# A change to a kernel

A Trainium2 kernel in Tile for eight cores. Each change is traced through the code before it is run; then its result is given, and at the end why.

## The reference

~~~python
import numpy as np
import jax
import jax.numpy as jnp
def _softmax(x, axis=-1):
    return jax.nn.softmax(x, axis=axis)
def _gelu(x):
    return jax.nn.gelu(x, approximate=True)
def _silu(x):
    return jax.nn.silu(x)
def _sigmoid(x):
    return jax.nn.sigmoid(x)
def _layernorm(x, axis=-1, eps=1e-05):
    m = jnp.mean(x, axis=axis, keepdims=True)
    v = jnp.var(x, axis=axis, keepdims=True)
    return (x - m) / jnp.sqrt(v + eps)
def _scatter_add(tgt, idx, src, axis=0):
    return tgt.at[idx].add(src)
def _segment_sum(src, seg, n):
    return jax.ops.segment_sum(src, seg, n)
kernel_name = 'mk_xattn_seq_d1_seqx_r2_879c67'
def setup_float32(seed: int=0):
    np.random.seed(seed)
    _w = jnp.asarray
    def _rec_inputs():
        import jax
        import jax.numpy as jnp
        _rk = jax.random.key(0)
        x = 7.22e-05 + 1 * jax.random.normal(jax.random.fold_in(_rk, 1), (32, 256, 1024), jnp.float32)
        _lenS = 256 - jax.random.randint(jax.random.fold_in(_rk, 7), (32,), 0, max(1, 256 // 4) + 1, jnp.int32)
        _lenS2 = 256 - jax.random.randint(jax.random.fold_in(_rk, 8), (32,), 0, max(1, 256 // 4) + 1, jnp.int32)
        _ctx_2048P = jax.random.normal(jax.random.fold_in(_rk, 11), (32, 16, 1024), jnp.float32)
        _ctx_2048c = jax.random.dirichlet(jax.random.fold_in(_rk, 511), 0.3 * jnp.ones((16,), jnp.float32), (32, 256))
        _ctx_2048t = jnp.einsum('bsk,bkd->bsd', _ctx_2048c, _ctx_2048P)
        _ctx_2048t = _ctx_2048t * jax.lax.rsqrt(jnp.mean(jnp.square(_ctx_2048t)) + 1e-12) * 0.953939
        ctx_2048 = 4.13588e-05 + 0.999923 * (_ctx_2048t + 0.3 * jax.random.normal(jax.random.fold_in(_rk, 611), (32, 256, 1024), jnp.float32))
        return (x, ctx_2048)
    x, ctx_2048 = _rec_inputs()
    def _L0_xattn_setup():
        import jax, jax.numpy as jnp
        import numpy as np
        B, C, N = (8, 256, 1024)
        key = jax.random.key(0)
        ks = jax.random.split(key, 7)
        s = 1.0 / np.sqrt(C)
        return {'x': jax.random.normal(ks[0], (B, C, N), dtype=jnp.float32), 'y': jax.random.normal(ks[1], (B, C, N), dtype=jnp.float32), 'w_qk': jax.random.normal(ks[2], (C, C), dtype=jnp.float32) * s, 'w_v': jax.random.normal(ks[3], (C, C), dtype=jnp.float32) * s, 'b_v': jax.random.normal(ks[4], (C,), dtype=jnp.float32) * s, 'w_t': jax.random.normal(ks[5], (C, C), dtype=jnp.float32) * s, 'b_t': jax.random.normal(ks[6], (C,), dtype=jnp.float32) * s}
    _L0_xattn_all = _L0_xattn_setup()
    _L0_xattn_in = {k: v for k, v in _L0_xattn_all.items() if k in ('w_qk', 'w_v', 'b_v', 'w_t', 'b_t')}
    del _L0_xattn_all
    return {'x': x, 'ctx_2048': ctx_2048, 'L0_xattn_w_qk': _L0_xattn_in['w_qk'], 'L0_xattn_w_v': _L0_xattn_in['w_v'], 'L0_xattn_b_v': _L0_xattn_in['b_v'], 'L0_xattn_w_t': _L0_xattn_in['w_t'], 'L0_xattn_b_t': _L0_xattn_in['b_t']}
def reference_float32(x, ctx_2048, L0_xattn_w_qk, L0_xattn_w_v, L0_xattn_b_v, L0_xattn_w_t, L0_xattn_b_t):
    import jax
    import jax.numpy as jnp
    def _L0_xattn_ref(x, y, w_qk, w_v, b_v, w_t, b_t):
        import jax, jax.numpy as jnp
        import numpy as np
        B, C, N = (8, 256, 1024)
        x_q = jnp.einsum('oc,bcn->bno', w_qk, y)
        x_k = jnp.einsum('oc,bcn->bon', w_qk, x)
        x_v = jnp.einsum('oc,bcn->bon', w_v, x) + b_v[None, :, None]
        energy = jnp.einsum('bnc,bcm->bnm', x_q, x_k)
        attention = jax.nn.softmax(energy, axis=-1)
        attention = attention / (1e-07 + attention.sum(axis=1, keepdims=True))
        x_r = jnp.einsum('bcn,bnm->bcm', x_v, attention)
        x_r = jax.nn.relu(jnp.einsum('oc,bcn->bon', w_t, x - x_r) + b_t[None, :, None])
        return x + x_r
    x = _L0_xattn_ref(x, ctx_2048, L0_xattn_w_qk, L0_xattn_w_v, L0_xattn_b_v, L0_xattn_w_t, L0_xattn_b_t)
    return x
_drawn_inputs = setup_float32
def setup_float32(seed=0):
    import zlib
    import numpy as np
    out = dict(_drawn_inputs(seed))
    spreads = {}
    factors = {}
    for name, (base, spread) in spreads.items():
        noise = np.random.default_rng([zlib.crc32(name.encode()), seed]).standard_normal(out[name].shape)
        drawn = base * np.exp(spread * noise) if base else spread * noise
        out[name] = jnp.asarray(drawn.astype(out[name].dtype))
    for name, factor in factors.items():
        out[name] = (out[name] * factor).astype(out[name].dtype)
    return out
def setup_inputs():
    return {k: jnp.asarray(v).astype(jnp.bfloat16) for k, v in setup_float32(0).items()}
def reference(**inputs):
    out = reference_float32(**{k: v.astype(jnp.float32) for k, v in inputs.items()})
    return jax.tree.map(lambda v: v.astype(jnp.bfloat16), out)
~~~

## The kernel

This version passes the check below.

~~~python
import concourse.bass as bass
from concourse import mybir
from concourse.libnrt import (
    PhysicalAddress,
    get_dma_mask_from_physical,
    logical_to_physical_core_id,
)
from concourse.masks import make_identity
BF = mybir.dt.bfloat16
F32 = mybir.dt.float32
ALU = mybir.AluOpType
ACTF = mybir.ActivationFunctionType
ENG = mybir.EngineType
AX = mybir.AxisListType
NB = 4
DRAM_B = 1
NQ = 4
QW = 256
VP = 264
N_ARMS = 128
N_WARM = 4
AHEAD = (9,)
BZ, BM = 6, 7
PARTS = (2, 3, 5, 6)
def input_shard_spec():
    s = (("core_a", "core_b", "hbm"), None, None)
    return {"x": s, "ctx_2048": s}
def _route(arm, r):
    base = arm.logical - arm.logical % 8
    me = logical_to_physical_core_id(arm.logical, arm.node_id_4, trn_type="TRN2")
    to = logical_to_physical_core_id(base + r, arm.node_id_4, trn_type="TRN2")
    pa = PhysicalAddress.from_phys(to, node_id=arm.node_id_4)
    return pa, get_dma_mask_from_physical(me, to)
def kernel(tc, ins, outs):
    nc = tc.nc
    x, y = ins["x"], ins["ctx_2048"]
    w_qk, w_v, b_v = ins["L0_xattn_w_qk"], ins["L0_xattn_w_v"], ins["L0_xattn_b_v"]
    w_t, b_t = ins["L0_xattn_w_t"], ins["L0_xattn_b_t"]
    out = outs[0]
    with (
        tc.tile_pool(name="const", bufs=1) as cp,
        tc.tile_pool(name="big", bufs=1) as bp,
        tc.tile_pool(name="kxp", bufs=2) as kxp,
        tc.tile_pool(name="ep", bufs=18) as ep,
        tc.tile_pool(name="vp", bufs=2) as vp,
        tc.tile_pool(name="zp", bufs=6) as zp,
        tc.tile_pool(name="st", bufs=8) as st,
        tc.tile_pool(name="ps", bufs=1, space=bass.MemoryType.PSUM) as ps,
        tc.tile_pool(name="dram", bufs=1, space=bass.MemoryType.DRAM) as dp,
    ):
        chunks = []
        for b in range(NB):
            for q in range(NQ):
                halves = b == NB - 1
                chunks += [(b, q, ot, 1) for ot in range(2)] if halves else [(b, q, 0, 2)]
        land, res = {}, {}
        for b, q, k0, nk in chunks:
            pool = dp if b < DRAM_B else bp
            land[b, q, k0] = pool.tile([128, 7, nk, QW], BF, name=f"land{b}_{q}_{k0}")
            res[b, q, k0] = bp.tile([128, nk, QW], BF, name=f"res{b}_{q}_{k0}")
        wqk = cp.tile([128, 2, 256], BF, name="wqk")
        wv = cp.tile([128, 2, 256], BF, name="wv")
        wt = cp.tile([128, 2, 256], BF, name="wt")
        bv = cp.tile([128, 2], BF, name="bv")
        btb = cp.tile([128, 256], BF, name="btb")
        xs = [bp.tile([128, 2, 1024], BF, name=f"xs{b}") for b in range(NB)]
        ys = [bp.tile([128, 2, 1024], BF, name=f"ys{b}") for b in range(NB)]
        xv = [x[b].rearrange("(k p) m -> p k m", p=128) for b in range(NB)]
        yv = [y[b].rearrange("(k p) m -> p k m", p=128) for b in range(NB)]
        nc.sync.dma_start(out=wqk[:], in_=w_qk.rearrange("(k p) c -> p k c", p=128))
        for h in range(2):
            nc.scalar.dma_start(out=xs[0][:, :, h * 512:(h + 1) * 512], in_=xv[0][:, :, h * 512:(h + 1) * 512])
        for h in range(2):
            nc.sync.dma_start(out=ys[0][:, :, h * 512:(h + 1) * 512], in_=yv[0][:, :, h * 512:(h + 1) * 512])
        for t, w in ((wt, w_t), (wv, w_v)):
            nc.sync.dma_start(out=t[:], in_=w.rearrange("(k p) c -> p k c", p=128))
        with nc.allow_non_contiguous_dma(reason="256 bias elements"):
            nc.sync.dma_start(out=bv[:], in_=b_v.rearrange("(k p) -> p k", p=128))
        nc.sync.dma_start(out=btb[:], in_=b_t.rearrange("(o c) -> o c", o=1).to_broadcast([128, 256]))
        for b in range(1, NB):
            nc.sync.dma_start(out=xs[b][:], in_=xv[b])
            nc.sync.dma_start(out=ys[b][:], in_=yv[b])
        ident = cp.tile([128, 128], BF, name="ident")
        make_identity(nc, ident[:])
        warm = cp.tile([128, 512], BF, name="warm")
        tiny = cp.tile([128, 1], F32, name="tiny")
        negI = cp.tile([128, 128], BF, name="negI")
        bvb = cp.tile([128, 2, 128], BF, name="bvb")
        for k in range(2):
            nc.gpsimd.tensor_copy(bvb[:, k], bv[:, k:k + 1].to_broadcast([128, 128]))
        G = cp.tile([128, 2, 256], BF, name="G")
        wtT = cp.tile([128, 2, 256], BF, name="wtT")
        UT = cp.tile([128, 2, 257], BF, name="UT")
        nc.gpsimd.memset(UT[:, :, 256:257], 0.0)
        eps_row = cp.tile([128, 257], F32, name="eps_row")
        cub = cp.tile([128, 256], F32, name="cub")
        kx, E, rs, rcs, vs, zt = {}, {}, {}, {}, {}, {}
        late = []
        def bank(k, w, dtype=F32):
            t = ps.tile([128, w], dtype, name=f"bank{k}", offset=k * 2048)
            return t[:]
        def halves(p):
            return p.rearrange("p (a c) -> p a c", a=2)
        def flush():
            for fn in late:
                fn()
            late.clear()
        def project_k(b, ct, h, p):
            for k in range(2):
                nc.tensor.matmul(p, lhsT=G[:, k, ct * 128:(ct + 1) * 128],
                                 rhs=xs[b][:, k, h * 512:(h + 1) * 512], start=k == 0, stop=k == 1)
        def energy(b, i, between=None):
            e = ps.tile([128, 1024], F32, name="e", offset=(8 * b + i) % 3 * 4096)
            for h in range(2):
                if h and between:
                    between()
                for k in range(2):
                    nc.tensor.matmul(e[:, h * 512:(h + 1) * 512], lhsT=ys[b][:, k, i * 128:(i + 1) * 128],
                                     rhs=kx[b, k, h][:], start=k == 0, stop=k == 1)
            return e
        def transpose_wt():
            tp = bank(BM, 512, BF).rearrange("p (a b c) -> p a b c", a=2, b=2)
            for k in range(2):
                for c in range(2):
                    nc.tensor.transpose(tp[:, c, k], wt[:, k, c * 128:(c + 1) * 128], ident[:])
            nc.scalar.copy(wtT[:], tp.rearrange("p a b c -> p a (b c)"))
        def softmax(b, i, e):
            nm = st.tile([128, 1], F32, name="nm")
            nc.vector.tensor_reduce(nm[:], e[:], axis=AX.X, op=ALU.max, negate=True)
            et = ep.tile([128, 1024], BF, name="E")
            s = st.tile([128, 1], F32, name="s")
            nc.scalar.activation(et[:], e[:], ACTF.Exp, bias=nm[:], accum_out=s[:])
            E[b, i] = et
            rs[b, i] = s
        def row_weight(b, i):
            if i == 0:
                vs[b] = vp.tile([128, 8, VP], BF, name="vs")
            r = st.tile([128, 1], F32, name="r")
            nc.vector.reciprocal(r[:], rs[b, i][:])
            with nc.allow_low_precision(reason="a matmul operand"):
                nc.vector.reciprocal(vs[b][:, i, 0:1], rs[b, i][:])
            rs[b, i] = r
        def project_v(b, i, p, on_dve=False):
            for k in range(2):
                nc.tensor.matmul(p, lhsT=xs[b][:, k, i * 128:(i + 1) * 128], rhs=UT[:, k, 0:p.shape[-1]],
                                 start=k == 0, stop=k == 1)
            p = p[:, 0:256]
            if on_dve:
                return lambda: nc.vector.tensor_scalar_mul(vs[b][:, i, 1:257], p, rs[b, i][:])
            return lambda: nc.scalar.activation(vs[b][:, i, 1:257], p, ACTF.Copy, scale=rs[b, i][:])
        def attend_bank(k, ot=None, copy=nc.scalar.copy):
            c0, c1 = (0, 257) if ot is None else (0, 129) if ot == 0 else (129, 257)
            z = bank(k, c1 - c0)
            copy(z, eps_row[:, c0:c1])
            return z
        def attend(b, i, z, ot=None, ns=range(8)):
            c0, c1 = (0, 257) if ot is None else (0, 129) if ot == 0 else (129, 257)
            for n in ns:
                nc.tensor.matmul(z, lhsT=E[b, n][:, i * 128:(i + 1) * 128], rhs=vs[b][:, n, c0:c1],
                                 start=False, stop=n == 7, skip_group_check=True)
            if ns[-1] < 7:
                return
            if ot != 1:
                rcs[b, i] = st.tile([128, 1], F32, name="rc")
                nc.vector.reciprocal(rcs[b, i][:], z[:, 0:1])
                z, c0 = z[:, 1:], 1
            t = zp.tile([128, c1 - c0], BF, name="zt" if ot is None else f"zt{ot}")
            nc.vector.scalar_tensor_tensor(out=t[:], in0=z, scalar=rcs[b, i][:], in1=cub[:, c0 - 1:c1 - 1],
                                           op0=ALU.mult, op1=ALU.add)
            for o in range(2):
                if ot is None:
                    zt[b, i, o] = t[:, o * 128:(o + 1) * 128]
                elif ot == o:
                    zt[b, i, o] = t[:]
        def relu_add(r, f, x_):
            nc.vector.scalar_tensor_tensor(out=r, in0=f, scalar=0.0, in1=x_, op0=ALU.max, op1=ALU.add)
        def project_t(b, f, ot, c0, w):
            for k in range(2):
                nc.tensor.matmul(f, lhsT=wtT[:, k, ot * 128:(ot + 1) * 128], rhs=xs[b][:, k, c0:c0 + w],
                                 start=k == 0, stop=False)
        def subtract_z(b, f, ot, i, stop):
            nc.tensor.matmul(f, lhsT=zt[b, i, ot], rhs=negI[:], start=False, stop=stop)
        def final(b, i0, n, k=BM):
            w = n * 128
            f = halves(bank(k, 2 * w))
            for ot in range(2):
                project_t(b, f[:, ot], ot, i0 * 128, w)
                for j in range(n):
                    subtract_z(b, f[:, ot, j * 128:(j + 1) * 128], ot, i0 + j, j == n - 1)
            q, c0 = i0 // 2, i0 % 2 * 128
            late.append(lambda: relu_add(res[b, q, 0][:, :, c0:c0 + w], f, xs[b][:, :, i0 * 128:i0 * 128 + w]))
        def final_row(b, q, ot, k):
            f = bank(k, QW)
            project_t(b, f, ot, q * QW, QW)
            for j in range(2):
                subtract_z(b, f[:, j * 128:(j + 1) * 128], ot, 2 * q + j, j == 1)
            late.append(lambda: relu_add(res[b, q, ot][:, 0], f, xs[b][:, ot, q * QW:(q + 1) * QW]))
        def project_k_part(b, part, k, evacuate):
            ct, h = part % 2, part // 2
            p = bank(k, 512)
            project_k(b, ct, h, p)
            kx[b, ct, h] = kxp.tile([128, 512], BF, name=f"kx{ct}{h}")
            return lambda: evacuate(kx[b, ct, h][:], p)
        with tc.manual_schedule(engines={ENG.PE, ENG.DVE, ENG.Activation}):
            nc.vector.memset(warm[:], 0.0)
            nc.vector.memset(eps_row[:, 0:1], 1e-7)
            nc.scalar.activation(tiny[:], warm[:, 0:1], ACTF.Exp)
            nc.vector.tensor_scalar_mul(negI[:], ident[:], -1.0)
            wp = bank(0, 512)
            for _ in range(N_WARM):
                nc.tensor.matmul(wp, lhsT=warm[:, 0:128], rhs=warm[:], start=True, stop=True)
            for ct, k_ in enumerate((BM, BZ)):
                g = bank(k_, 256)
                for k in range(2):
                    nc.tensor.matmul(g, lhsT=wqk[:, k, ct * 128:(ct + 1) * 128], rhs=wqk[:, k],
                                     start=k == 0, stop=k == 1)
                (nc.vector.tensor_copy if ct else nc.scalar.copy)(G[:, ct], g)
            for h in range(2):
                for ct in range(2):
                    project_k_part(0, 2 * h + ct, 2 + 2 * h + ct, nc.vector.tensor_copy if ct else nc.scalar.copy)()
            def free_bank(s):
                return (s + 1) % 3 * 2
            z9 = None
            for s in range(8 * NB - 8):
                b, i = divmod(s, 8)
                e = e_next if s in AHEAD else energy(b, i, transpose_wt if s == 0 else None)
                if s == 0:
                    u = halves(bank(BZ, 512))
                    for ct in range(2):
                        for k in range(2):
                            nc.tensor.matmul(u[:, ct], lhsT=wv[:, k, ct * 128:(ct + 1) * 128], rhs=wtT[:, k],
                                             start=k == 0, stop=k == 1)
                    nc.scalar.copy(UT[:, :, 0:256], u)
                flush()
                if b:
                    z = z9 if s == 9 else attend_bank(BZ, copy=nc.vector.tensor_copy if s == 8 else nc.scalar.copy)
                    if i == 0:
                        row_weight(b - 1, 7)
                if b and i == 0:
                    v = s - 1
                elif i > 1:
                    v = s - 2
                else:
                    v = None
                if v is not None:
                    project_v(v // 8, v % 8, bank(BM, 256))()
                elif b and i == 1:
                    project_k_part(b + 1, 0, BM, nc.scalar.copy)()
                if s == 8:
                    z9 = attend_bank(free_bank(9))
                if s + 1 in AHEAD:
                    e_next = energy(1, i + 1)
                softmax(b, i, e)
                if i:
                    row_weight(b, i - 1)
                if s == 4:
                    ub = bank(BZ, 256)
                    for k in range(2):
                        nc.tensor.matmul(ub, lhsT=bvb[:, k], rhs=wtT[:, k], start=k == 0, stop=k == 1)
                    nc.vector.tensor_tensor(out=cub[:], in0=ub, in1=btb[:], op=ALU.subtract)
                    nc.gpsimd.tensor_add(eps_row[:, 1:257], cub[:], btb[:])
                    nc.gpsimd.tensor_scalar_mul(eps_row[:, 1:257], eps_row[:, 1:257], -1e-7)
                if b:
                    attend(b - 1, i, z)
                if b == 0 and i in PARTS:
                    late.append(project_k_part(1, PARTS.index(i), BZ, nc.vector.tensor_copy))
                if b in (1, 2) and i in (1, 3, 5):
                    late.append(project_k_part(b + 1, (i + 1) // 2, BM, nc.vector.tensor_copy))
                if i == 7:
                    late.append(project_v(b, 6, bank(BM if b else BZ, 257), on_dve=True))
                if b and i in (2, 4, 6):
                    final(b - 1, i - 2, 2)
                if b > 1 and i == 0:
                    final(b - 2, 6, 2)
            b = NB - 1
            blocks = ((0,), (1,), (2, 3), (4,), (5, 6), (7,), (), ())
            finals = (None, (0, 1), (1, 1), (2, 2), (4, 1), (5, 1), (6, 2), None)
            zf, z2 = None, {}
            for i in range(8):
                s = 8 * b + i
                e = energy(b, i)
                flush()
                zs = [zf] if zf is not None else []
                if len(zs) < len(blocks[i]):
                    zs.append(attend_bank(BZ))
                if i == 0:
                    row_weight(b - 1, 7)
                    project_v(b - 1, 7, bank(BM, 256))()
                elif i > 1:
                    project_v(b, i - 2, bank(BM, 256))()
                zf = attend_bank(free_bank(s + 1)) if i < 7 and len(blocks[i + 1]) == 2 else None
                if i == 6:
                    z2[0, 0], z2[1, 0] = attend_bank(4, 0), attend_bank(5, 0)
                if i == 7:
                    row_weight(b, 6)
                    project_v(b, 6, bank(BZ, 256))()
                    z2[0, 1], z2[1, 1] = attend_bank(0, 1), attend_bank(1, 1)
                softmax(b, i, e)
                if 0 < i < 7:
                    row_weight(b, i - 1)
                for j, z in zip(blocks[i], zs):
                    attend(b - 1, j, z)
                if i == 0:
                    final(b - 2, 6, 2)
                elif finals[i]:
                    final(b - 1, *finals[i])
            four = [(j, ot) for ot in range(2) for j in range(2)]
            for ns in (range(6), range(6, 7)):
                for j, ot in four:
                    attend(b, j, z2[j, ot], ot, ns)
            v7 = project_v(b, 7, bank(BM, 256))
            z20 = attend_bank(BZ, 0, nc.vector.tensor_copy)
            row_weight(b, 7)
            v7()
            z30 = attend_bank(2, 0)
            for j, ot in four:
                attend(b, j, z2[j, ot], ot, range(7, 8))
            attend(b, 2, z20, 0)
            final_row(b, 0, 0, BM)
            flush()
            attend(b, 3, z30, 0)
            final_row(b, 0, 1, 3)
            def attend_pair(pair, ot, ks):
                zs = [attend_bank(k, ot) for k in ks]
                flush()
                for j in range(2):
                    attend(b, 2 * pair + j, zs[j], ot)
            attend_pair(1, 1, (4, 5))
            final_row(b, 1, 0, BM)
            attend_pair(2, 0, (0, 1))
            final_row(b, 1, 1, BZ)
            attend_pair(2, 1, (2, 3))
            final_row(b, 2, 0, BM)
            attend_pair(3, 0, (4, 5))
            final_row(b, 2, 1, BZ)
            attend_pair(3, 1, (0, 1))
            final_row(b, 3, 0, BM)
            flush()
            final_row(b, 3, 1, BZ)
            flush()
        allands = [land[c[:3]][:] for c in chunks]
        dst = out.rearrange("(r b) (k p) m -> b p r k m", b=NB, p=128)
        with tc.collective(replica_groups=[list(range(8))], shared_outs=allands, sems=len(chunks)) as cc:
            for arm in tc.SwitchCoreId([ENG.Pool, ENG.SP], n=N_ARMS):
                me = arm.logical % 8
                if me:
                    pa, mask = _route(arm, 0)
                    for j, c in enumerate(chunks):
                        cc.remote_dma(land[c[:3]][:, me - 1], res[c[:3]][:], remote_sem=cc.sems[j], pid=pa.pnc,
                                      routing_id=pa.rid, dma_engine_mask=mask)
                else:
                    cc.wait_entry_barrier(synchronizes=allands)
                    inc = 0
                    for r in range(1, 8):
                        base = arm.logical
                        me_p = logical_to_physical_core_id(base + r, arm.node_id_4, trn_type="TRN2")
                        to_p = logical_to_physical_core_id(base, arm.node_id_4, trn_type="TRN2")
                        inc += bin(get_dma_mask_from_physical(me_p, to_p)).count("1")
                    for j, (b, q, k0, nk) in enumerate(chunks):
                        ms = slice(q * QW, (q + 1) * QW)
                        nc.sync.dma_start(out=dst[b, :, 0, k0:k0 + nk, ms], in_=res[b, q, k0][:])
                        cc.wait_inc(cc.sems[j], inc, acquire=[land[b, q, k0][:]])
                        for k in range(nk):
                            nc.sync.dma_start(out=dst[b, :, 1:8, k0 + k, ms], in_=land[b, q, k0][:, :, k])
~~~

## The check

Each version is built for the chip and then run in the instruction-level simulator with its race detector on. The run must end, and the outputs must be finite and agree with the reference within bounds. A version can fail by a data race, a semaphore race, a deadlock, NaN or inf, wrong values, a read of memory that it has not written, or a refusal by the build. The simulator fills memory that was never written with NaN and refuses most reads of bytes that still belong to an earlier tile. Tile gives a tile its slot at its first write; tiles of one tag take their slots in the order in which the code first writes them, while other ready work may be reordered; a deadlock over slots is found when the kernel is built.

## Change 1, to the kernel above

~~~diff
--- before.py
+++ after.py
@@ -19,7 +19,7 @@
 VP = 264
 N_ARMS = 128
 N_WARM = 4
-AHEAD = (9,)
+AHEAD = (9, 10)
 BZ, BM = 6, 7
 PARTS = (2, 3, 5, 6)
 def input_shard_spec():
@@ -153,25 +153,29 @@
             z = bank(k, c1 - c0)
             copy(z, eps_row[:, c0:c1])
             return z
-        def attend(b, i, z, ot=None, ns=range(8)):
+        def attend(b, i, z, ot=None, ns=range(8), defer=False):
             c0, c1 = (0, 257) if ot is None else (0, 129) if ot == 0 else (129, 257)
             for n in ns:
                 nc.tensor.matmul(z, lhsT=E[b, n][:, i * 128:(i + 1) * 128], rhs=vs[b][:, n, c0:c1],
                                  start=False, stop=n == 7, skip_group_check=True)
-            if ns[-1] < 7:
-                return
-            if ot != 1:
-                rcs[b, i] = st.tile([128, 1], F32, name="rc")
-                nc.vector.reciprocal(rcs[b, i][:], z[:, 0:1])
-                z, c0 = z[:, 1:], 1
-            t = zp.tile([128, c1 - c0], BF, name="zt" if ot is None else f"zt{ot}")
-            nc.vector.scalar_tensor_tensor(out=t[:], in0=z, scalar=rcs[b, i][:], in1=cub[:, c0 - 1:c1 - 1],
-                                           op0=ALU.mult, op1=ALU.add)
-            for o in range(2):
-                if ot is None:
-                    zt[b, i, o] = t[:, o * 128:(o + 1) * 128]
-                elif ot == o:
-                    zt[b, i, o] = t[:]
+            def normalize():
+                w0, zv = c0, z
+                if ot != 1:
+                    rcs[b, i] = st.tile([128, 1], F32, name="rc")
+                    nc.vector.reciprocal(rcs[b, i][:], z[:, 0:1])
+                    zv, w0 = z[:, 1:], 1
+                t = zp.tile([128, c1 - w0], BF, name="zt" if ot is None else f"zt{ot}")
+                nc.vector.scalar_tensor_tensor(out=t[:], in0=zv, scalar=rcs[b, i][:], in1=cub[:, w0 - 1:c1 - 1],
+                                               op0=ALU.mult, op1=ALU.add)
+                for o in range(2):
+                    if ot is None:
+                        zt[b, i, o] = t[:, o * 128:(o + 1) * 128]
+                    elif ot == o:
+                        zt[b, i, o] = t[:]
+            if defer:
+                return normalize
+            if ns[-1] == 7:
+                normalize()
         def relu_add(r, f, x_):
             nc.vector.scalar_tensor_tensor(out=r, in0=f, scalar=0.0, in1=x_, op0=ALU.max, op1=ALU.add)
         def project_t(b, f, ot, c0, w):
@@ -220,10 +224,11 @@
                     project_k_part(0, 2 * h + ct, 2 + 2 * h + ct, nc.vector.tensor_copy if ct else nc.scalar.copy)()
             def free_bank(s):
                 return (s + 1) % 3 * 2
-            z9 = None
             for s in range(8 * NB - 8):
                 b, i = divmod(s, 8)
                 e = e_next if s in AHEAD else energy(b, i, transpose_wt if s == 0 else None)
+                if s + 1 in AHEAD:
+                    e_next = energy(1, i + 1)
                 if s == 0:
                     u = halves(bank(BZ, 512))
                     for ct in range(2):
@@ -233,7 +238,7 @@
                     nc.scalar.copy(UT[:, :, 0:256], u)
                 flush()
                 if b:
-                    z = z9 if s == 9 else attend_bank(BZ, copy=nc.vector.tensor_copy if s == 8 else nc.scalar.copy)
+                    z = attend_bank(BZ, copy=nc.vector.tensor_copy if s == 8 else nc.scalar.copy)
                     if i == 0:
                         row_weight(b - 1, 7)
                 if b and i == 0:
@@ -246,10 +251,6 @@
                     project_v(v // 8, v % 8, bank(BM, 256))()
                 elif b and i == 1:
                     project_k_part(b + 1, 0, BM, nc.scalar.copy)()
-                if s == 8:
-                    z9 = attend_bank(free_bank(9))
-                if s + 1 in AHEAD:
-                    e_next = energy(1, i + 1)
                 softmax(b, i, e)
                 if i:
                     row_weight(b, i - 1)
@@ -273,8 +274,8 @@
                 if b > 1 and i == 0:
                     final(b - 2, 6, 2)
             b = NB - 1
-            blocks = ((0,), (1,), (2, 3), (4,), (5, 6), (7,), (), ())
-            finals = (None, (0, 1), (1, 1), (2, 2), (4, 1), (5, 1), (6, 2), None)
+            blocks = ((0,), (1,), (2, 3), (4,), (5,), (6,), (7,), ())
+            finals = (None, (0, 1), (1, 1), (2, 2), (4, 1), (5, 1), None, (6, 2))
             zf, z2 = None, {}
             for i in range(8):
                 s = 8 * b + i
@@ -286,15 +287,19 @@
                 if i == 0:
                     row_weight(b - 1, 7)
                     project_v(b - 1, 7, bank(BM, 256))()
+                elif i == 7:
+                    row_weight(b, 6)
+                    v = halves(bank(BM, 512)).rearrange("p a c -> p a c")
+                    v5, v6 = [project_v(b, n, v[:, n - 5]) for n in (5, 6)]
+                    v5()
+                    v6()
                 elif i > 1:
                     project_v(b, i - 2, bank(BM, 256))()
                 zf = attend_bank(free_bank(s + 1)) if i < 7 and len(blocks[i + 1]) == 2 else None
                 if i == 6:
                     z2[0, 0], z2[1, 0] = attend_bank(4, 0), attend_bank(5, 0)
                 if i == 7:
-                    row_weight(b, 6)
-                    project_v(b, 6, bank(BZ, 256))()
-                    z2[0, 1], z2[1, 1] = attend_bank(0, 1), attend_bank(1, 1)
+                    z2[0, 1], z2[1, 1] = attend_bank(0, 1, nc.vector.tensor_copy), attend_bank(1, 1)
                 softmax(b, i, e)
                 if 0 < i < 7:
                     row_weight(b, i - 1)
@@ -305,7 +310,8 @@
                 elif finals[i]:
                     final(b - 1, *finals[i])
             four = [(j, ot) for ot in range(2) for j in range(2)]
-            for ns in (range(6), range(6, 7)):
+            flush()
+            for ns in (range(5), range(5, 7)):
                 for j, ot in four:
                     attend(b, j, z2[j, ot], ot, ns)
             v7 = project_v(b, 7, bank(BM, 256))
@@ -313,11 +319,14 @@
             row_weight(b, 7)
             v7()
             z30 = attend_bank(2, 0)
-            for j, ot in four:
-                attend(b, j, z2[j, ot], ot, range(7, 8))
-            attend(b, 2, z20, 0)
+            for j in range(2):
+                attend(b, j, z2[j, 0], 0, range(7, 8))
+            norms = [attend(b, j, z2[j, 1], 1, range(7, 8), defer=True) for j in range(2)]
+            norms.append(attend(b, 2, z20, 0, defer=True))
             final_row(b, 0, 0, BM)
             flush()
+            for normalize in norms:
+                normalize()
             attend(b, 3, z30, 0)
             final_row(b, 0, 1, 3)
             def attend_pair(pair, ot, ks):
~~~

### Trace

1. The diff, in order.
- `AHEAD = (9, 10)`: energy tiles of steps 9 and 10 are issued one step early.
- `attend` gains `defer`; its tail becomes the closure `normalize` (tags `rc`, `zt`, `zt0`, `zt1`).
- Main loop: `e_next` moves right after `e`; `z9` in a free bank goes, and step 9 uses bank 6.
- Last batch: `blocks` and `finals` change.
- i = 7: `v5` and `v6` share bank 7; bank 6 is no longer used for v6; `z2[0, 1]` is seeded by DVE.
- Tail: a new `flush()`, ranges 5 and 5..6, and deferred normalizations `norms`.

2. Energy banks. The offset `(8 * b + i) % 3 * 4096` gives banks 4,5 at s=8, banks 0,1 at s=9, banks 2,3 at s=10 and banks 4,5 at s=11. At s=8, energy 9 needs banks 0,1, last held by e6, whose max and exp were issued at s=6. At s=9, `e = e_next` takes e9 before `e_next = energy(1, 2)` overwrites the name; e10 takes banks 2,3 from e7, read at s=7. At s=10 `e = e_next` is e10, and 11 is not in `AHEAD`. Energy 11 takes banks 4,5, read by `softmax` at s=8. No tile waits for a reader issued later, and at most two e tiles are alive, as at the old step 8.

3. Do the early energies read operands before they are written? They read `kx[1, k, h]`. Parts 0 to 3 are queued at i = 2, 3, 5, 6 and evacuated by `flush()` at s = 3, 4, 6, 7. All precede s=8. `kx[2,0,0]`, issued at s=9, takes the slot of batch 0, whose last reader is energy 7. `ys[1]` arrives by a tracked DMA.

4. Step 9's z is now in bank 6. `attend_bank` copies `eps_row` in and the matmuls run with `start=False`. The Trainium skill's PSUM page says ScalarE and VectorE writes leave `has_written` alone, so the 257 columns need bits already set. The last start matmul in bank 6 is `project_v(b, 6, bank(BM if b else BZ, 257), on_dve=True)` at s=7, which covers columns 0 to 256. Step 8's attend has no start. The bits stand at s=9. The previous z there is normalized at s=8, ahead of the Activation copy at s=9.

5. The removed v6 projection in bank 6 was a start matmul of 256 columns. Does `z20 = attend_bank(BZ, 0, ...)`, 129 columns wide, still find its bits? From s=8 up to that point bank 6 carries only attends without start, so bits 0 to 256 survive from s=7. The removal loses nothing.

6. Last batch by hand, with s=24+i.
- i=0: block 0 in bank 6.
- i=1: block 1 in bank 6, and `zf = attend_bank(free_bank(26))` is bank 0. e24 had it and is read; bits are full from its 512-column matmuls.
- i=2: blocks 2 and 3 in banks 0 and 6; energy 26 is in 4,5.
- i=3: energy 27 takes 0,1 after block 2 was normalized at i=2. `len(blocks[4])` is 1, so `zf` is None.
- i=4, 5, 6: blocks 5, 6, 7 each in bank 6, each seeded after the previous normalization.
- i=7: `zs` and `blocks[7]` are both empty.

All eight blocks occur once.

7. Finals: (0,1), (1,1), (2,2), (4,1), (5,1), then (6,2) at i=7 cover 0 to 7. At i=4, `final(2, 4, 1)` reads `zt[2,4]` from i=3. At i=5, block 5 comes from i=4. At i=7, blocks 6 and 7 come from i=5 and i=6. Tag `zt` holds at most three or four waiting tiles against 6 slots. Column placement is `q, c0 = i0 // 2, i0 % 2 * 128`, giving (2,0), (2,128), (3,0): the result is complete.

8. v5 and v6 in bank 7: `halves(bank(BM, 512))` is [128,2,256], exactly 2048 bytes; the identity rearrange keeps it, and `v[:, n - 5]` is [128,256]. v6's start clears the bank's bits while v5's data is there. The page says only bits are cleared, and v5's group of two matmuls is already finished, so its sums stay. `v5()` is issued after both groups, and same-bank accesses are ordered. `rs[b,6]` becomes r through `row_weight(b, 6)` above; `rs[b,5]` did at i=6. v0 to v4 are issued at i=2..6, so none is missing or doubled.

9. The z2 banks: i=6 seeds 4 and 5, which e29 held and `softmax` read at i=5. i=7 seeds 0 and 1, held by e30 (30%3=0) and read at i=6. e31 is in 2,3. Every one of these has full bits from an energy. A DVE fp32 copy into PSUM is a legal 4-byte write.

10. `final(2, 6, 2)` at i=7 takes bank 7 after `v5()` and `v6()`. Its `relu_add` is late. Would `v7 = project_v(b, 7, bank(BM, 256))` then wait on a reader issued after it? The new `flush()` before the attend ranges issues that reader first.

11. Attend ranges 0..4, 5..6 and 7 cover each n once. `ns[-1]` is 4 or 6 in the first two, so `normalize` does not run. v5 and v6 were stored at i=7, v7 by `v7()`.

12. The closure: `w0, zv = c0, z` avoids rebinding outer names. For ot=0 the width is 129-1=128 with `cub[:, 0:128]`; for ot=1 it is 257-129=128 with `cub[:, 128:256]`; for None it is 256. These equal the old values. Each call owns its `z`, `i`, `ot`.

13. Deferral order. `final_row(b, 0, 0, BM)` reads `zt[3,0,0]` and `zt[3,1,0]`, normalized in the preceding loop. The ot=1 norms use `rcs[3,0]` and `rcs[3,1]` from that same loop. They read banks 0,1, and block 2 reads bank 6; all are issued before `final_row(b, 0, 1, 3)` needs `zt[3,*,1]`, before `attend_pair(2, 0, (0, 1))` reseeds 0,1, and before `final_row(b, 1, 1, BZ)`. `attend_pair(1, 1, (4, 5))` finds `rcs[3,2]` set. No bank is reseeded ahead of its reader.

14. Slots: `zt0` has eight tiles in 6 slots; the seventh, block 6, follows `final_row(b, 0, 0, BM)`, the last reader of the first. `rc` and `r` stay well inside 8.

15. Weighing: no step left a fault. The riskiest access is the seeded z in bank 6, now used at step 9 and for z20 without the v6 projection; the 257-column `project_v` at s=7 closes it, and the new `flush()` closes the bank 7 question. The forecast is that the version passes.

Verdict before the run: it passes the check (chance of passing: 91 in 100).

### Result

The version passed the check.

## Why change 1 passed

A near version gave wrong values:

~~~text
AssertionError: relative error 2.611695e+01 > 2e-2
assert 26.116951225142778 < 0.02
~~~

From that version to this one:

~~~diff
--- before.py
+++ after.py
@@ -290,5 +290,5 @@
                 elif i == 7:
                     row_weight(b, 6)
-                    v = halves(bank(BM, 512))
+                    v = halves(bank(BM, 512)).rearrange("p a c -> p a c")
                     v5, v6 = [project_v(b, n, v[:, n - 5]) for n in (5, 6)]
                     v5()
@@ -309,5 +309,5 @@
                     final(b - 2, 6, 2)
                 elif finals[i]:
-                    final(b - 1, *finals[i], BZ if i == 7 else BM)
+                    final(b - 1, *finals[i])
             four = [(j, ot) for ot in range(2) for j in range(2)]
             flush()
~~~

The weakest place is bank 6, where `z20 = attend_bank(BZ, 0, nc.vector.tensor_copy)` seeds columns 0 to 128 and `attend` adds with `start=False`. The rule is the Trainium skill's, on its PSUM page: VectorE and ScalarE writes leave `has_written` alone, and a start matmul clears the bits of the whole 2 KiB bank on the quadrants it writes.

In this version bank 6 sees no start matmul from s=8 until z20. The 257-column `project_v` of s=7 left those bits set, and `final(b - 1, *finals[i])` works in bank 7, whose next user, v7, starts its own group.

The near version passed `BZ if i == 7 else BM`; its other differing line is an identity rearrange and changes no address. There `final(2, 6, 2)` runs two start groups in bank 6. The group for ot=1 clears all bits and sets only columns 256 to 511. The first attend matmul on z20 then overwrites the seed in columns 0 to 128, and the rest accumulate. What is lost is 1e-7 in the sum column and the matching offsets in the others.

The message reports only finite wrong values, `relative error 2.611695e+01`. A likely reading is that some attention column sums of block 2 are small beside 1e-7. Both halves of block 2 are scaled by `rcs[3, 2]`, which now lacks the 1e-7. The half with ot=0 has lost its offsets too and becomes a plain weighted mean. The half with ot=1, seeded in bank 4 by `attend_pair(1, 1, (4, 5))`, keeps its offsets of order 1e-7, and their quotient by a much smaller sum grows large. No run isolates the columns.

On a chip. No chip run of this version is shown, and a pass in the simulator leaves that open.

The trace in hindsight. The forecast was right. Steps 4 and 5 decided it: the bits of bank 6 must survive from s=7 to z20, and "bank 6 carries only attends without start" holds on a recount. Step 7 recounted the finals and step 10 placed `final(2, 6, 2)` in bank 7, but neither said that bank 6 would lose the seed there; the near version's run shows that cost. The pass settles, for the simulator, the shared bank of v5 and v6 in step 8 and the deferred order in step 13.

To carry over. When a matmul group moves to another PSUM bank, check whether a later group there is seeded by VectorE or ScalarE and runs with `start=False`, and which columns keep their `has_written` bits after the last start matmul.
